# A change to a kernel

A Trainium2 kernel in Tile. Each change is traced through the code before it is run; then its result is given, and at the end why.

## The inputs

From the reference program:

~~~python
kernel_name = 'mk_gnn_ffn_d4_gnn_r16_cf23c2'
~~~

The reference program's inputs, by name, type and shape:

~~~text
x: float32 [625, 512]
src: int32 [10000]
dst: int32 [10000]
edge_weight: float32 [10000]
L0_gnn_W: float32 [512, 512]
L0_gnn_b: float32 [512]
L0_ffn_ln1_g: float32 [512]
L0_ffn_ln1_b: float32 [512]
L0_ffn_Wq: float32 [512, 512]
L0_ffn_bq: float32 [512]
L0_ffn_Wk: float32 [512, 512]
L0_ffn_bk: float32 [512]
L0_ffn_Wv: float32 [512, 512]
L0_ffn_bv: float32 [512]
L0_ffn_Wo: float32 [512, 512]
L0_ffn_bo: float32 [512]
L0_ffn_gate_W: float32 [512, 8]
L0_ffn_gate_b: float32 [8]
L0_ffn_W1: float32 [8, 512, 2048]
L0_ffn_b1: float32 [8, 2048]
L0_ffn_W2: float32 [8, 2048, 512]
L0_ffn_b2: float32 [8, 512]
L1_gnn_W: float32 [512, 512]
L1_gnn_b: float32 [512]
L1_ffn_ln_g: float32 [512]
L1_ffn_ln_b: float32 [512]
L1_ffn_wg_group: float32 [512, 4]
L1_ffn_wg_inner: float32 [4, 512, 8]
L1_ffn_W1: float32 [4, 8, 512, 128]
L1_ffn_b1: float32 [4, 8, 128]
L1_ffn_W2: float32 [4, 8, 128, 512]
L1_ffn_b2: float32 [4, 8, 512]
L1_ffn_gln_g: float32 [4, 512]
L1_ffn_gln_b: float32 [4, 512]
L2_gnn_gate_W: float32 [512, 4]
L2_gnn_gate_b: float32 [4]
L2_gnn_Wl: float32 [4, 2, 512, 512]
L2_gnn_bl: float32 [4, 2, 512]
L2_gnn_Wr: float32 [4, 2, 512, 512]
L2_ffn_W_ih: float32 [4, 2048, 512]
L2_ffn_W_hh: float32 [4, 2048, 512]
L2_ffn_b_ih: float32 [4, 2048]
L2_ffn_b_hh: float32 [4, 2048]
L2_ffn_W_sel: float32 [4, 1536]
L2_ffn_b_sel: float32 [4]
L3_gnn_W1: float32 [512, 1024]
L3_gnn_b1: float32 [1024]
L3_gnn_W2: float32 [1024, 512]
L3_gnn_b2: float32 [512]
L3_ffn_pos_w: float32 [512, 1, 3]
L3_ffn_pos_b: float32 [512]
L3_ffn_qkv_w: float32 [1536, 512]
L3_ffn_qkv_b: float32 [1536]
L3_ffn_wo_w: float32 [512, 512]
L3_ffn_wo_b: float32 [512]
~~~

## The kernel

This version passes the check below. Parts that the changes do not touch are left out, as marked.

~~~python
from contextlib import ExitStack
import concourse.bass as bass
import concourse.tile as tile
from concourse import mybir
from concourse.bass import ds
from concourse._compat import with_exitstack
F32 = mybir.dt.float32
F16 = mybir.dt.float16
BF16 = mybir.dt.bfloat16
I32 = mybir.dt.int32
U32 = mybir.dt.uint32
U16 = mybir.dt.uint16
# ... lines 13 to 15 left out
ET = mybir.EngineType
PSUM = bass.MemoryType.PSUM
DRAM = bass.MemoryType.DRAM
N, D, P, NT = 625, 512, 125, 5
KC = D // 128
HALVES = ((0, 313), (313, 312))
EDGES = 10000
EC = EDGES // P
CAP = 32
EPS = 1e-5
NEG = -3.0e38
FAR = -1.0e30
HEADS = 8
STEPS = 25
BLOCKS = N // STEPS
SLOTS = 128
# ... lines 32 to 37 stand in the diff
        nc = tc.nc
        pool = lambda name, bufs, **k: stack.enter_context(tc.tile_pool(name=name, bufs=bufs, **k))
        self.keep = pool("keep", 1)
        self.dram = pool("scratch", 1, space=DRAM)
        self.stack = stack
        self.open_mid("right")
        part = self.keep.tile([128, 1], F32, name="part")
        nc.gpsimd.iota(part, pattern=[[0, 1]], base=0, channel_multiplier=1,
                       allow_small_or_imprecise_dtypes=True)
        self.ident = self.keep.tile([128, 128], F32, name="ident")
        nc.vector.tensor_scalar(self.ident, self.iota[:, :128], part, None, op0=ALU.is_equal)
        self.ones = self.keep.tile([128, 128], F32, name="ones")
        nc.vector.memset(self.ones, 1.0)
        self.graph = {
            k: self.dram.tile([P, NT, N], F32, name=f"graph_{k}") for k in ("weighted", "mean", "sym")
        }
    def open_mid(self, side):
        self.outer, self.smalls, self.inner = (self.stack.enter_context(ExitStack()) for _ in range(3))
# ... lines 56 to 63 left out
    def weight(self, src, a, behind=None):
        t = self.weights.tile([128, 2048], F32, name="w")
        v = t.rearrange("p (a b) -> p a b", a=a)
        if behind is not None:
# ... lines 68 to 130 left out
    def feature_major(self, ps, dst, src, copy=None):
# ... lines 132 to 170 left out
    def aggregate_T(self, ps, dst, m, h):
        for f in range(KC):
            for i, (n0, w) in enumerate(HALVES):
                pa = ps.tile([128, 512], F32, name="pa")
# ... lines 175 to 178 left out
    def linear(self, out, xT, t, w, start=True, stop=True):
# ... lines 180 to 183 left out
    def linear_T(self, out, xT, n0, w, wt, c, start=True, stop=True):
# ... lines 185 to 188 left out
    def attention(self, qT, kT, v, wo, scale, topk, finish):
        nc, tc = self.nc, self.tc
        PAIRS = HEADS // 2
        turns = [(t, c) for t in range(NT) for c in range(PAIRS)]
        with ExitStack() as st:
            E = st.enter_context
            work = E(tc.tile_pool(name="att", bufs=2))
# ... lines 196 to 200 left out
            state = {}
# ... lines 202 to 246 left out
            def transposes(i, x):
                if not x:
                    state[i] = state[i], work.tile([P, 2, NT, P], F32, name="pT")
# ... lines 250 to 261 left out
            def pv(i):
                t, c = turns[i]
                _, pT = state.pop(i)
                if c == 0:
                    state["oT"] = work.tile([128, PAIRS, P], F32, name="oT")
# ... lines 267 to 305 left out
def graph_and_L0_gnn(C):
    nc, tc, I = C.nc, C.tc, C.ins
    W0, W1 = 512, N - 512
    with ExitStack() as st:
        E = st.enter_context
        pool = E(tc.tile_pool(name="g", bufs=1))
        T = lambda shape, name, dtype=F32: pool.tile(shape, dtype, name=name)
# ... lines 313 to 345 left out
        def sort(t):
# ... lines 347 to 363 left out
            def weights():
                half = lambda i, h: parts[:, t, i].bitcast(U16)[:, h::2]
# ... lines 366 to 379 left out
        bias = C.row_bcast(pool, I["L0_gnn_b"], D, "bias")
# ... lines 381 to 390 left out
        with ExitStack() as st2:
# ... lines 392 to 395 left out
            for t in range(NT):
# ... lines 397 to 401 left out
                for c in range(CAP):
                    hd = hot_dst(hot, where[:, t, 1, c:c + 1])
                    hs = one_hots(hot, where[:, t, 0, c:c + 1], [parts[:, t, k, c:c + 1] for k in range(3)], P)
                    for k in range(4):
                        i = min(k, 1)
                        first, last = c == 0 and k < 2, c == CAP - 1 and k in (0, 3)
# ... lines 408 to 456 left out
        ps = E(tc.tile_pool(name="g_ps2", bufs=3, space=PSUM))
        drow, inv, trow, srow = (T([P, N], k) for k in ("drow", "inv", "trow", "srow"))
        m, sym, m0 = (T([P, NT, N], k) for k in ("m", "sym", "m0"))
        xT = T([128, KC, N], "xT")
# ... lines 461 to 507 left out
        C.stats = C.small.tile([P, NT, 6], F32, name="ln_st")
# ... lines 509 to 518 left out
        for n0, w_ in HALVES:
# ... lines 520 to 537 left out
def L0_ffn(C):
    nc, tc, I = C.nc, C.tc, C.ins
    E8, FF = 8, 2048
    W = lambda name: I["L0_ffn_" + name]
    C.ahead = C.stack.enter_context(ExitStack())
    ahead = C.ahead.enter_context(tc.tile_pool(name="ahead", bufs=1))
    with ExitStack() as st:
# ... lines 545 to 549 left out
        loaded = {}
# ... lines 551 to 562 left out
        C.layernorm(xn, C.x, st=C.stats)
        t_tok = pool.tile([P, NT, D], F32, name="t_tok")
        with ExitStack() as st2:
            apool = st2.enter_context(tc.tile_pool(name="aa", bufs=1))
# ... lines 567 to 570 left out
                xT = apool.tile([128, KC, N], F32, name="xT")
# ... lines 572 to 614 left out
        with ExitStack() as st2:
            E2 = st2.enter_context
            rpool = E2(tc.tile_pool(name="a_r", bufs=1))
            R = lambda shape, name: rpool.tile(shape, F32, name=name)
# ... lines 619 to 626 left out
            to = rpool.tile([P, NT], U32, name="to")
# ... lines 628 to 640 left out
            G = rpool.tile([P, NT, E8 * SLOTS], BF16, name="G")
# ... lines 642 to 646 left out
            with tc.tile_pool(name="a_ps3", bufs=2, space=PSUM) as ps, tc.tile_pool(name="a_at", bufs=1) as work:
# ... lines 648 to 715 left out
            work = E2(tc.tile_pool(name="a_work", bufs=2))
            ps_h = E2(tc.tile_pool(name="a_ps_h", bufs=2, space=PSUM))
            ps_y = E2(tc.tile_pool(name="a_ps_y", bufs=1, space=PSUM))
            ps_o = E2(tc.tile_pool(name="a_ps_o", bufs=1, space=PSUM))
# ... lines 720 to 779 left out
def L0_late(C, pool, tT, sel):
    nc, tc = C.nc, C.tc
    E8 = 8
    W = lambda name: C.ins["L0_ffn_" + name]
    with ExitStack() as st:
# ... lines 785 to 795 left out
                po = ps.tile([P, D], F32, name="po")
# ... lines 797 to 801 left out
        ps_o = E(tc.tile_pool(name="al_ps_o", bufs=1, space=PSUM))
# ... lines 803 to 824 left out
    nc, tc, I = C.nc, C.tc, C.ins
# ... lines 826 to 828 left out
        ps = E(tc.tile_pool(name="b_ps", bufs=2, space=PSUM))
        bias = C.row_bcast(pool, I["L1_gnn_b"], D, "bias")
# ... lines 831 to 833 left out
        xT = pool.tile([128, KC, N], F32, name="xT")
# ... lines 835 to 850 left out
def L1_ffn(C):
    nc, tc, I = C.nc, C.tc, C.ins
    G, EX, NG = 4, 8, 5
    ALL, AT = G * EX, 10
    W = lambda name: I["L1_ffn_" + name]
    with ExitStack() as st:
        E = st.enter_context
        pool = E(tc.tile_pool(name="c", bufs=1))
        R = lambda shape, name: pool.tile(shape, F32, name=name)
        ring = E(tc.tile_pool(name="c_w", bufs=RING))
        parts = [(g, q, n) for g in range(G) for q in range(2) for n in ("W1", "W2")]
        loaded = {}
# ... lines 863 to 880 left out
        C.gate_w = C.small.tile([128, KC, 4], F32, name="gate_w", bufs=1)
# ... lines 882 to 889 left out
        lg = pool.tile([P, NT, NG, EX], F32, name="lg")
        nc.vector.memset(lg, FAR)
        part, offs, beyond = R([128, 1], "part"), R([P, NT, G, 2], "offs"), R([P, 2, NT], "beyond")
        small_iota = dict(allow_small_or_imprecise_dtypes=True)
        nc.gpsimd.iota(part, pattern=[[0, 1]], base=0, channel_multiplier=1, **small_iota)
# ... lines 895 to 903 left out
        before = R([P, P], "before")
# ... lines 905 to 914 left out
        to = pool.tile([P, 4, NT], U32, name="to")
# ... lines 916 to 918 left out
        def fetch(e):
            fetched[e] = at_pool.tile([SLOTS, D], F32, name="at_e")
            nc.gpsimd.indirect_dma_start(out=fetched[e], out_offset=None, in_=nodes[:, :],
                                         in_offset=bass.IndirectOffsetOnAxis(ap=who[:, e:e + 1], axis=0))
        with tc.tile_pool(name="c_ps", bufs=2, space=PSUM) as ps, tc.tile_pool(name="c_x", bufs=1) as xpool:
# ... lines 924 to 926 left out
            xT = xpool.tile([128, KC, N], F32, name="xT")
# ... lines 928 to 1012 left out
            late, lj, slot = R([P, 4, NT], "late"), R([P, 2, NT], "lj"), R([P, 4, NT], "slot")
# ... lines 1014 to 1030 left out
        work = E(tc.tile_pool(name="c_work", bufs=3))
        ps_t = E(tc.tile_pool(name="c_ps_t", bufs=2, space=PSUM))
        ps_h = E(tc.tile_pool(name="c_ps_h", bufs=2, space=PSUM))
        ps_y = E(tc.tile_pool(name="c_ps_y", bufs=2, space=PSUM))
        ps_g = E(tc.tile_pool(name="c_ps_g", bufs=2, space=PSUM))
        zb = [work.tile([P, NT, D], F32, name="zb", bufs=1), z]
        def inputs(i):
            t, what = divmod(i, 3)
            cols = slice(t * P, (t + 1) * P)
            po = ps_g.tile([P, D], F32, name="pg")
# ... lines 1041 to 1048 left out
        state = {}
        def places(e):
# ... lines 1051 to 1054 left out
            state[e] = work.tile([128, KC, SLOTS], F32, name="xg", bufs=2)
# ... lines 1056 to 1058 left out
        def first(e):
# ... lines 1060 to 1065 left out
            state[e] = work.tile([128, SLOTS], F32, name="hid")
# ... lines 1067 to 1122 left out
def L1_late(C, zT, tf, ss, b1, made):
    nc, tc = C.nc, C.tc
    G, EX = 4, 8
    W = lambda name: C.ins["L1_ffn_" + name]
    with ExitStack() as st:
# ... lines 1128 to 1136 left out
        ps_o = E(tc.tile_pool(name="cl_ps_o", bufs=2, space=PSUM))
        out = pool.tile([P, NT, D], F32, name="out")
        for g in range(G):
            nc.vector.memset(out, 0.0)
            for ex in range(EX):
# ... lines 1142 to 1150 left out
                for t in range(NT):
                    po = ps_o.tile([P, D], F32, name="po")
# ... lines 1153 to 1155 left out
def L2_gnn(C):
    nc, tc, I = C.nc, C.tc, C.ins
    EX = 4
    W = lambda name: I["L2_gnn_" + name]
    with ExitStack() as st:
# ... lines 1161 to 1165 left out
        xT = pool.tile([128, KC, N], F32, name="xT")
# ... lines 1167 to 1193 left out
        work = E(tc.tile_pool(name="d_work", bufs=2))
        ps_h = E(tc.tile_pool(name="d_ps_h", bufs=3, space=PSUM))
        ps_o = E(tc.tile_pool(name="d_ps_o", bufs=4, space=PSUM))
        for e in range(EX):
            wl, wr = (C.weight(W(n)[e, 0].rearrange("(k p) n -> p k n", p=128), KC) for n in ("Wl", "Wr"))
            hT = work.tile([128, KC, N], F32, name="hT")
            for c in range(KC):
                for n0, w in HALVES:
                    ph = ps_h.tile([128, 512], F32, name="ph")
                    C.linear_T(ph[:, :w], aT, n0, w, wl, c, stop=False)
                    C.linear_T(ph[:, :w], xT, n0, w, wr, c, start=False)
                    nc.scalar.activation(hT[:, c, n0:n0 + w], ph[:, :w], AF.Relu,
                                         bias=bl[:, e * 8 + c:e * 8 + c + 1])
# ... lines 1207 to 1209 left out
            for t in range(NT):
                po = ps_o.tile([P, D], F32, name="po")
                C.linear(po, hT, t, wl)
                C.copy(t, hw[:, t], po)
            for t in range(NT):
                po = ps_o.tile([P, D], F32, name="po")
                C.linear(po, hT, t, wr, stop=False)
                C.aggregate(po, m, t, hw, start=False)
                y = work.tile([P, D], F32, name="y")
                nc.vector.tensor_add(y, po, b1[:P])
                nc.scalar.activation(y, y, AF.Relu, scale=gate[:, t, e:e + 1])
# ... lines 1221 to 1223 left out
                    nc.vector.tensor_add(C.x[:, t], C.x[:, t], y)
                    C.seen(t)
def L2_ffn(C):
    nc, tc, I = C.nc, C.tc, C.ins
# ... lines 1228 to 1235 stand in the diff
        E = st.enter_context
        px = E(tc.tile_pool(name="e_px", bufs=1, space=PSUM))
        kept = [px.tile([P, D], F32, name=f"x{t}") for t in range(NT - 1)]
        st1 = E(ExitStack())
        pool = st1.enter_context(tc.tile_pool(name="e", bufs=1))
        wp = [pool.tile([128, KC, 3, 4, 3, 128], BF16, name=f"wp{e}") for e in range(S)]
        def load_whh(dst, e, g, s0, n):
            q = ORDER[g]
            nc.sync.dma_start(dst, W("WhhT")[:, e, s0:s0 + n, q * D:(q + 1) * D])
        def split(raw, e, g, s0, s):
            part = lambda i: wp[e][:, s0 + s, i, :, g].rearrange("p j (u r) -> p u j r", r=32)
# ... lines 1247 to 1249 left out
            nc.scalar.copy(part(0), left)
            nc.vector.tensor_tensor(left, left, part(0), ALU.subtract)
            nc.scalar.copy(part(1), left)
            nc.vector.tensor_tensor(part(2), left, part(1), ALU.subtract)
        halves = [(e, g, s0) for e in range(S) for g in range(3) for s0 in (0, 2)]
        with ExitStack() as st2:
            E2 = st2.enter_context
            p2 = E2(tc.tile_pool(name="e_in", bufs=1))
            xT = p2.tile([128, KC, N], F32, name="xT")
            x4d = C.dram.tile([P, D], F32, name="x4d")
            with tc.tile_pool(name="e_ps", bufs=2, space=PSUM) as ps:
                for t in range(NT - 1):
                    nc.scalar.copy(kept[t], C.x[:, t])
# ... lines 1263 to 1268 stand in the diff
            praw = st4.enter_context(tc.tile_pool(name="e_raw", bufs=2, side="right"))
            pgt = E2(tc.tile_pool(name="e_gt", bufs=2))
            st3 = E2(ExitStack())
            ps = st3.enter_context(tc.tile_pool(name="e_ps1", bufs=2, space=PSUM))
            wx = p2.tile([128, KC, 8], F32, name="wx")
            nc.scalar.dma_start(wx, W("WselT")[:, 8:12])
            wsel = pool.tile([128, 2, 4, 8], F32, name="wsel")
            nc.scalar.dma_start(wsel.rearrange("p a s e -> p (a s) e"), W("WselT")[:, 0:8])
            near = p2.tile([128, 2, 4, S], BF16, name="near")
            nc.vector.tensor_scalar_mul(near, wsel[:, :, :, :S], 0.5)
            nc.vector.tensor_scalar_mul(wsel[:, 1], wsel[:, 1], 0.5)
            b = praw.tile([64, 2, 128], F32, name="raw")
            for i, name in enumerate(("b_ih", "b_hh")):
                nc.scalar.dma_start(b[:, i], W(name))
            nc.vector.tensor_add(b[:, 0], b[:, 0], b[:, 1])
            bsel = p2.tile([128, 1], F32, name="bsel")
# ... lines 1285 to 1287 left out
            rl = pgt.tile([128, HALVES[0][1], 4], F32, name="gt").rearrange("p n c -> p (n c)")
            rows, less = rl[:S, :N + 1], rl[:S, N + 1:2 * N + 1]
            nc.vector.memset(rows[:, 0:1], 0.0)
            for n0, n in HALVES:
                pt = ps.tile([128, 512], F32, name="pt")
                for k in range(KC):
                    nc.tensor.matmul(pt[:S, :n], wx[:, k, :S], xT[:, k, n0:n0 + n], start=k == 0, stop=k == KC - 1)
                nc.vector.tensor_copy(rows[:, 1 + n0:1 + n0 + n], pt[:S, :n])
            nc.vector.scalar_tensor_tensor(less, rows[:, :N], -KEPT, rows[:, 1:], op0=ALU.mult, op1=ALU.add)
            spread = praw.tile([S, 128], F32, name="raw")
            nc.gpsimd.memset(spread, 0.0)
            for e in range(S):
                nc.vector.tensor_copy(spread[:, 32 * e:32 * e + S], C.ident[:S, :S])
            drive = p2.tile([128, N], BF16, name="drive")
            for n0, n in HALVES:
                pt = ps.tile([128, 512], F32, name="pt")
                nc.tensor.matmul(pt[:, :n], spread, less[:, n0:n0 + n], start=True, stop=True)
# ... lines 1305 to 1311 stand in the diff
            lx = pgt.tile([128, HALVES[0][1], 4], F32, name="gt").rearrange("p n c -> p (n c)")[:S, :N + 1]
            nc.vector.tensor_scalar(lx[:, :N], rows[:, 1:], bsel[:S], None, op0=ALU.add)
            nc.vector.memset(lx[:, 0:1], FAR)
            nc.vector.memset(lx[0:1, 0:1], 0.0)
            nc.vector.memset(lx[:, N:], 0.0)
            nc.scalar.dma_start(xl, lx)
# ... lines 1318 to 1320 left out
            ahead, wo = [], [None] * S
            def load(upto):
                while len(ahead) < upto:
                    turn = len(ahead)
                    if turn < 4 * S:
                        q = ORDER[TURNS[turn % 4]]
                        ahead.append(C.weight(W("WihT")[turn // 4, :, q * 512:(q + 1) * 512].rearrange("(k p) n -> p k n", p=128), KC))
                    else:
                        e = turn - 4 * S
                        wo[e] = C.weights.tile([128, 2048], F32, name="w").rearrange("p (k n) -> p k n", k=KC)
                        load_whh(wo[e], e, 3, 0, KC)
                        ahead.append(None)
            cell = p2.tile([128, N, 4], BF16, name="cell")
            def driven(g, gt, n0, n):
                c, x = cell[:, n0:n0 + n], gt[:, :n]
# ... lines 1336 to 1348 stand in the diff
                n = min(n, N - 1 - n0)
                for s in range(4):
                    nc.tensor.matmul(pg[at, :n], near[:, i, s], cell[:, n0:n0 + n, s], start=s == 0, stop=s == 3)
                to = drive[at, n0 + 1:n0 + 1 + n]
                nc.vector.tensor_tensor(to, pg[at, :n], to, ALU.add)
            def bases():
                base = pgt.tile([128, HALVES[0][1], 4], F32, name="gt").rearrange("p n c -> p (n c)")[:, :N + 1]
                nc.vector.tensor_scalar(base[:, :N], drive, bsel, None, op0=ALU.add)
                nc.vector.memset(base[:, N:], 0.0)
# ... lines 1358 to 1376 stand in the diff
                            for k in range(KC):
                                nc.tensor.matmul(pg[:, :n], w[:, k, s * 128:(s + 1) * 128], xT[:, k, n0:n0 + n],
                                                 start=k == 0, stop=k == KC - 1)
                            c = (e * 4 + q) * 4 + s
                            if s % 2:
                                nc.scalar.activation(gt[:, :n, s], pg[:, :n], AF.Identity, scale=2.0 if g == 2 else 1.0,
                                                     bias=(bias_2 if g == 2 else bias)[:, c:c + 1])
                            elif g == 2:
# ... lines 1385 to 1415 stand in the diff
        kept.append(C.x[:, NT - 1])
        with tc.tile_pool(name="e_ps4", bufs=3, space=PSUM) as ps:
            for t in range(NT):
                pt = ps.tile([P, D], F32, name="pt")
                for s in range(KC):
                    nc.tensor.transpose(pt[:, s * 128:(s + 1) * 128], hist[:, 1 + t * P:1 + (t + 1) * P, s], C.ident)
                if t < NT - 1:
                    nc.scalar.copy(C.x[:, t], kept[t])
                    kept[t] = C.x[:, t]
# ... lines 1425 to 1431 stand in the diff
    gxb = [t_([128, S * 4, STEPS, 4], f"gxb{i}") for i in range(2)]
    xlb = [t_([1, S, STEPS + 1], f"xlb{i}") for i in range(2)]
    xvb = [t_([S, S, STEPS + 1], f"xvb{i}") for i in range(2)]
    xrow = t_([1, 8], "xrow")
    gl, gm, gi = t_([S, 8], "gl"), t_([S, 8], "gm"), t_([S, 8], "gi", U32)
    left = t_([128, KC, 2 * GAP + 1], "left")
    hT, r1, r2 = (left[:, :, k * GAP] for k in range(3))
    upper = left.bitcast(BF16)[:, :, 1::2]
    col = t_([128, 16, 3 * GAP + 1], "col")
    ga, go = t_([128, 12], "ga"), t_([128, 4], "go")
    act4, so = t_([128, 4, 4], "act4"), t_([128, 4], "so")
    c2 = act4[:, 3]
    prod = t_([128, 2, 4], "prod")
# ... lines 1445 to 1457 stand in the diff
    ones = C.ones[0:1, 0:S]
    late = "g x a ta b tb ga ifg o to ao pr c so th".split()
    early = "lg mx ix gl gm gs h r hb".split()
    sem = {k: nc.alloc_semaphore(f"lstm_{k}") for k in late + early}
    nums = [getattr(v, "num", v) for v in sem.values()]
    assert nums == list(range(nums[0], nums[0] + len(nums))), nums
    late, early = range(nums[0], nums[len(late)]), range(nums[len(late)], nums[-1] + 1)
# ... lines 1465 to 1488 stand in the diff
                    pool.wait_ge(sem["lg"], 1)
                    pool.sem_clear(late)
                    for k in ("go", "ga0", "cl"):
                        pool.sem_inc(sem[k])
                    pool.wait_ge(sem["ga"], 1)
                    pool.sem_clear(early)
# ... lines 1495 to 1510 stand in the diff
                    m.then_inc(sem["lg"])
                def gates(e, out, gs, k):
                    s, i = divmod(k, 3)
                    for j in range(4):
                        m = pe.matmul(out[32 * j:32 * j + 2 * GAP + 1], upper[:, s],
                                      wp[e][:, s, i, j, gs[0]:gs[1]].rearrange("p g n -> p (g n)"), start=k == 0, stop=k == 11,
                                      skip_group_check=True)
                        yield m
                def opened(e, ss):
                    for s in ss:
                        for j in range(4):
                            m = pe.matmul(po[32 * j:32 * j + 1].rearrange("p (u r) -> p u r", r=32), left[:, s, 0:1],
                                          wo[e][:, s].rearrange("p (u j r) -> p j u r", u=4, j=4)[:, j],
                                          start=s == 0, stop=s == KC - 1, skip_group_check=True)
                    return m
                def tree(reg, k, to):
                    pe.br_lt(reg, 2, on_true=name(k + "01"), on_false=name(k + "23"))
                    with body(k + "01"):
                        pe.br_lt(reg, 1, on_true=name(to(0)), on_false=name(to(1)))
                    yield
                    with body(k + "23"):
                        pe.br_lt(reg, 3, on_true=name(to(2)), on_false=name(to(3)))
                    yield
                def guessed(e):
                    with body(f"guess{e}"):
                        logits()
                        pe.br(name(f"first{e}"))
                    with body(f"first{e}"):
                        opened(e, (0,))
                        pe.wait_ge(sem["hb"], 1)
                        for k in range(10):
                            list(gates(e, pa, (0, 2), k))
                        pe.wait_ge(sem["ix"], 1)
                        pe.reg_load(cell, ix[0:1, 0:1])
                        pe.br_eq(cell, e, on_true=name(f"rest{e}"), on_false=name("missed"))
                    with body(f"rest{e}"):
                        pe.wait_ge(sem["cl"], 1).then_inc(sem["cl"], -1)
                        for k in (10, 11):
                            ms = list(gates(e, pa, (0, 2), k))
                        ms[-1].then_inc(sem["a"])
# ... lines 1551 to 1578 stand in the diff
                    if u == STEPS - 1 and b < BLOCKS - 2:
                        m.then_inc(free[b % 2][1])
                    act.wait_ge(sem["ga"], 2)
                    act.activation(act4[:, 0:3].rearrange("p g s -> p (g s)"), ga, AF.Tanh, scale=0.5).then_inc(sem["ifg"])
                    act.wait_ge(sem["ao"], 1)
# ... lines 1584 to 1589 stand in the diff
                dve.memset(gi.bitcast(F32), 0.0).then_inc(sem["g"])
                dve.tensor_copy(xrow[:, :S], xlb[0][:, :, 0]).then_inc(sem["x"])
                dve.memset(c2, 0.0).then_inc(sem["c"])
                dve.memset(so, 0.0).then_inc(sem["so"])
                wait("so")
# ... lines 1595 to 1601 stand in the diff
                        dve.tensor_tensor(hT, th, so, ALU.mult).then_inc(sem["h"])
                        wait("h")
                        dve.tensor_tensor(r1, hT, upper[:, :, 0], ALU.subtract).then_inc(sem["r"])
                        wait("r")
                        dve.tensor_tensor(r2, r1, upper[:, :, GAP], ALU.subtract).then_inc(sem["hb"])
                        wait("lg")
                        dve.max(mx, lg).then_inc(sem["mx"])
                        dve.scalar_tensor_tensor(gl[:, :S], lg[:, :S], KEPT, xvb[b % 2][:, :, ds(u + 1, 1)].rearrange("p i u -> p (i u)"),
                                                 op0=ALU.mult, op1=ALU.add).then_inc(sem["gl"])
                        wait("mx")
                        dve.max_index(ix, mx, lg).then_inc(sem["ix"])
# ... lines 1613 to 1618 left out
                        cell = nc.values_load(ix[0:1, 0:1], engines=(ET.DVE,), min_val=0, max_val=S - 1,
                                              skip_runtime_bounds_check_because="the argmax of four")
                        dve.tensor_copy(col[:, :, 3 * GAP], gxs[:, ds(cell, 1), :, ds(u, 1), :].rearrange("p a g u c -> p (a g) (u c)")
# ... lines 1622 to 1624 left out
                        dve.transpose(col[:, :8, :32], pa.rearrange("p (b r) -> p b r", r=32)).then_inc(sem["ta"])
# ... lines 1626 to 1628 left out
                        dve.transpose(col[:, 8:12, :32], pb.rearrange("p (b r) -> p b r", r=32)).then_inc(sem["tb"])
# ... lines 1630 to 1632 left out
                        dve.transpose(col[:, 12:, :32], po.rearrange("p (s r) -> p s r", r=32)).then_inc(sem["to"])
                        wait("ce").then_inc(sem["ce"], -1)
                        wait("ifg")
                        dve.scalar_tensor_tensor(prod, act4[:, 0:2], 1.0, act4[:, 2:4], op0=ALU.add, op1=ALU.mult
                                                 ).then_inc(sem["pr"])
                        wait("to")
                        dve.tensor_tensor(go, col[:, 12:, 0], col[:, 12:, 3 * GAP], ALU.add).then_inc(sem["ao"])
                        wait("pr")
                        dve.scalar_tensor_tensor(c2, prod[:, 1], 0.5, prod[:, 0], op0=ALU.mult, op1=ALU.add
                                                 ).then_inc(sem["c"])
                    if b < BLOCKS - 2:
                        dve.sem_inc(free[b % 2][0])
# ... lines 1645 to 1651 stand in the diff
    W = lambda name: I["L3_gnn_" + name]
    K2 = 8
    with ExitStack() as st:
        E = st.enter_context
        pool = E(tc.tile_pool(name="f", bufs=1))
        ps = E(tc.tile_pool(name="f_ps", bufs=2, space=PSUM))
# ... lines 1658 to 1660 left out
        part = lambda n, j: (W(n)[:, j * 512:(j + 1) * 512] if n == "W1" else W(n)[j * 512:(j + 1) * 512, :]
                             ).rearrange("(k p) n -> p k n", p=128)
        w1 = [C.weight(part("W1", j), KC, xn[0:1, NT - 1, 0:1]) for j in range(2)]
        w2 = [C.weight(part("W2", 0), KC, xn[0:1, NT - 1, 0:1])]
# ... lines 1665 to 1669 left out
        for j in range(2):
            for c in range(4):
                for n0, w in HALVES:
                    ph = ps.tile([128, 512], F32, name="pa")
                    C.linear_T(ph[:, :w], aT, n0, w, w1[j], c)
                    nc.scalar.activation(hT[:, j * 4 + c, n0:n0 + w], ph[:, :w], AF.Relu,
                                         bias=b1[:, j * 4 + c:j * 4 + c + 1])
        w2.append(C.weight(part("W2", 1), KC))
        hw = pool.tile([P, NT, D], F32, name="hw")
        for t in range(NT):
            po = ps.tile([P, D], F32, name="po")
            C.linear(po, hT[:, 0:4], t, w2[0], stop=False)
            C.linear(po, hT[:, 4:8], t, w2[1], start=False)
            C.copy(t, hw[:, t], po)
        for t in range(NT):
            po = ps.tile([P, D], F32, name="po")
            C.aggregate(po, m, t, hw)
            y = pool.tile([P, D], F32, name="y", bufs=2)
            nc.vector.tensor_add(y, po, b2[:P])
            nc.vector.scalar_tensor_tensor(C.x[:, t], y, 0.0, C.x[:, t], op0=ALU.max, op1=ALU.add)
            C.seen(t)
def L3_ffn(C):
    nc, tc, I = C.nc, C.tc, C.ins
    W = lambda name: I["L3_ffn_" + name]
    with ExitStack() as st:
# ... lines 1695 to 1699 left out
        with tc.tile_pool(name="h_ps", bufs=2, space=PSUM) as ps:
# ... lines 1701 to 1705 left out
            xT = pool.tile([128, KC, N], F32, name="xT")
# ... lines 1707 to 1709 left out
            pb = C.columns(pool, ps, W("pos_b").rearrange("(k p) -> k p", p=128), KC, "pb")
# ... lines 1711 to 1720 left out
            for j, dst in enumerate((qT, kT)):
                w = C.weight(W("qkv_wT")[:, j * 512:(j + 1) * 512].rearrange("(k p) n -> p k n", p=128), KC)
                for c in range(KC):
                    for n0, n in HALVES:
                        pq = ps.tile([128, 512], F32, name="pq")
                        C.linear_T(pq[:, :n], yT, n0, n, w, c)
                        nc.scalar.activation(dst[:, c, n0:n0 + n], pq[:, :n], AF.Identity,
                                             bias=col[:, j * 4 + c:j * 4 + c + 1])
# ... lines 1729 to 1736 left out
        def finish(t, out):
            for half in range(2):
                part = C.x[:, t, half * 256:(half + 1) * 256]
# ... lines 1740 to 1745 left out
    C = Ctx(tc, ins, out, ctx)
    for phase in PHASES:
        phase(C)
def laid_out(inputs):
    import numpy as np
    a = {k: np.asarray(v) for k, v in inputs.items()}
    put = lambda name, v: a.__setitem__(name, np.ascontiguousarray(v))
# ... lines 1753 to 1781 left out
~~~

## The check

Each version is built for the chip and then run in the instruction-level simulator with its race detector on. The run must end, and the outputs must be finite and agree with the reference within bounds. A version can fail by a data race, a semaphore race, a deadlock, NaN or inf, wrong values, a read of memory that it has not written, or a refusal by the build. The simulator fills memory that was never written with NaN and refuses most reads of bytes that still belong to an earlier tile. Tile gives a tile its slot at its first write; tiles of one tag take their slots in the order in which the code first writes them, while other ready work may be reordered; a deadlock over slots is found when the kernel is built. The race detector takes semaphore waits and drains, with what follows from them, as order. Queue order serves between TensorE's matmuls and transposes, except in the row-tile case below; on another engine it does not order a compute instruction's write after an earlier compute instruction's read, whatever the distance. It also counts as data races, when nothing orders them, two engines on one PSUM bank and 32-partition quadrant, reads included; two matmuls from different row tiles of one tiling mode into one bank and quadrant; and two Pool instructions in which different Q7 cores both read or both write the same 16 partitions, the cores being counted from each operand's start partition. A wait on an engine's compute instruction covers its earlier compute instructions. Most reads of SBUF or PSUM bytes last written under another tensor's name are refused, padding included.

## Change 1, to the kernel above

~~~diff
--- before.py
+++ after.py
@@ -32,6 +32,9 @@
 RING = 6
 GAP = 11
 KEPT = 0.45
+BEFORE = 7 * STEPS
+BEHIND = (N - BEFORE) // 3
+LATER = tuple((c, e, g, s, k) for c in range(3) for e in range(4) for g in (1, 3) for s in range(KC) for k in range(KC))
 class Ctx:
     def __init__(self, tc, ins, out, stack):
         self.tc, self.nc, self.ins, self.out = tc, tc.nc, ins, out
@@ -1228,8 +1231,9 @@
     S = 4
     W = lambda name: I["L2_ffn_" + name]
     ORDER = (0, 1, 3, 2)
-    TURNS = (0, 2, 3, 1)
+    TURNS = (0, 2, 1, 3)
     gx = C.dram.tile([S, 4, 128, N * 4], F32, name="gx")
+    xTd = C.dram.tile([KC, 128, N], F32, name="xTd")
     xl = C.dram.tile([S, N + 1], F32, name="xl")
     xv = C.dram.tile([S, S, N + 1], F32, name="xv")
     with ExitStack() as st:
@@ -1263,6 +1267,7 @@
                 nc.scalar.dma_start(x4d, C.x[:, NT - 1])
                 C.normed(C.x)
                 C.feature_major(ps, xT, C.x)
+            nc.sync.dma_start(xTd.rearrange("k p n -> p k n"), xT)
             C.inner.close()
             C.smalls.close()
             st4 = E(ExitStack())
@@ -1305,7 +1310,7 @@
                 nc.vector.tensor_copy(drive[:, n0:n0 + n], pt[:, :n])
             pt = ps.tile([128, 512], F32, name="pt")
             nc.tensor.transpose(pt[:, :64], b[:, 0], C.ident[:64, :64])
-            bias = p2.tile([128, 64], F32, name="bias")
+            bias = pool.tile([128, 64], F32, name="bias")
             nc.vector.tensor_copy(bias, pt[:, :64])
             bias_2 = p2.tile([128, 64], F32, name="bias_2")
             nc.vector.tensor_scalar_mul(bias_2, bias, 2.0)
@@ -1336,13 +1341,11 @@
                 if g == 0:
                     nc.scalar.activation(c, x, AF.Tanh, scale=0.5)
                     return
-                if g == 3:
-                    nc.scalar.activation(c, c, AF.Tanh, scale=0.5)
                 nc.scalar.activation(x, x, AF.Tanh, scale=0.5)
-                if g == 2:
-                    nc.vector.scalar_tensor_tensor(c, c, 1.0, x, op0=ALU.add, op1=ALU.mult)
-                else:
-                    nc.vector.scalar_tensor_tensor(c, x, 1.0, c, op0=ALU.add, op1=ALU.mult)
+                nc.vector.scalar_tensor_tensor(c, c, 1.0, x, op0=ALU.add, op1=ALU.mult)
+            def bent(n0, n):
+                c = cell[:, n0:n0 + n]
+                nc.scalar.activation(c, c, AF.Tanh, scale=0.5)
             def share(e, i, n0, n):
                 pg = ps.tile([128, 512], F32, name="pg")
                 at = slice(32 * e, 32 * e + S)
@@ -1358,19 +1361,29 @@
                 for e in range(S):
                     nc.scalar.dma_start(xv[e], base[32 * e:32 * e + S])
             waiting = []
+            def turned():
+                nonlocal waiting
+                due, waiting = waiting, []
+                for f, *then in due:
+                    f()
+                    if then:
+                        waiting.append(tuple(then))
+            taken = 0
             load(1)
             for e in range(S):
                 for r, g in enumerate(TURNS):
                     q = ORDER[g]
                     turn = e * 4 + r
                     w = ahead[turn]
+                    whole = g in (0, 2)
                     pieces = []
-                    for half in halves[turn * 2:turn * 2 + 2]:
+                    for half in halves[taken:taken + (3 if whole else 1)]:
                         raw = praw.tile([128, 2, D], F32, name="raw")
                         load_whh(raw, *half, 2)
                         pieces += [(raw, *half, s) for s in range(2)]
+                    taken += len(pieces) // 2
                     load(turn + 3)
-                    for n0, n in HALVES:
+                    for n0, n in HALVES if whole else ((0, BEFORE),):
                         gt = pgt.tile([128, HALVES[0][1], 4], F32, name="gt")
                         for s in range(4):
                             pg = ps.tile([128, 512], F32, name="pg")
@@ -1385,31 +1398,31 @@
                                 nc.vector.tensor_scalar(gt[:, :n, s], pg[:, :n], bias[:, c:c + 1], 2.0, op0=ALU.add, op1=ALU.mult)
                             else:
                                 nc.vector.tensor_scalar(gt[:, :n, s], pg[:, :n], bias[:, c:c + 1], None, op0=ALU.add)
-                            if s % 2 and pieces:
+                            if pieces and (s % 2 or (whole and s)):
                                 split(*pieces.pop(0))
-                            if s == 2:
-                                due, waiting = waiting, []
-                                for f, then in due:
-                                    f()
-                                    waiting += then
-                        part = {2: 1, 3: 0}.get(g)
-                        then = [] if part is None else [(lambda a=(e, part, n0, n): share(*a), [(bases, [])] if n0 and turn == 4 * S - 2 else [])]
-                        if g != 1:
-                            waiting.append((lambda a=(g, gt, n0, n): driven(*a), then))
+                            if s == 2 or (not whole and s != 1 and e == S - 1):
+                                turned()
+                        if g == 0:
+                            waiting.append((lambda a=(g, gt, n0, n): driven(*a),))
+                        elif whole:
+                            waiting.append((lambda a=(g, gt, n0, n): driven(*a), lambda a=(e, 1, n0, n): share(*a),
+                                            lambda a=(n0, n): bent(*a), lambda a=(e, 0, n0, n): share(*a))
+                                           + ((bases,) if e == S - 1 and n0 else ()))
                         nc.sync.dma_start(gx[e, g, :, n0 * 4:(n0 + n) * 4], gt[:, :n].rearrange("p n c -> p (n c)"))
-                    if len(halves) == 2 * turn + 2:
+                    assert not pieces
+                    if taken == len(halves) and wo[3] is None:
                         st4.close()
                         last = E(tc.tile_pool(name="e_wo", bufs=1, side="right"))
                         wo[3] = last.tile([128, KC, D], F32, name="wo3")
                         load_whh(wo[3], 3, 3, 0, KC)
-            for f, _ in waiting:
-                f()
+            while waiting:
+                turned()
             load(4 * S + 3)
             outer = C.outer
         hist = E(tc.tile_pool(name="e_hist2", bufs=1, side="right")).tile([128, N + 1, KC], F32, name="hist")
         state = st1.enter_context(tc.tile_pool(name="e_state", bufs=1))
         with tc.tile_pool(name="e_ps3", bufs=1, space=PSUM) as ps:
-            recurrence(C, state, ps, wp, wo, wsel, gx, xl, xv, hist)
+            recurrence(C, state, ps, wp, wo, wsel, gx, xl, xv, hist, xTd, W("WihT"), bias, ORDER)
         st1.close()
         C.open_mid("left")
         nc.sync.dma_start(C.x[:, NT - 1], x4d)
@@ -1425,7 +1438,7 @@
                 nc.vector.tensor_add(C.x[:, t], kept[t], pt)
                 C.seen(t)
     outer.close()
-def recurrence(C, pool, ps, wp, wo, wsel, gx, xl, xv, hist):
+def recurrence(C, pool, ps, wp, wo, wsel, gx, xl, xv, hist, xTd, wih, bias, order):
     nc, tc = C.nc, C.tc
     S = 4
     t_ = lambda shape, name, dtype=F32: pool.tile(shape, dtype, name=name)
@@ -1445,13 +1458,16 @@
     th = t_([128, 4], "th")
     mx, ix = t_([S, 8], "mx"), t_([S, 8], "ix", U32)
     pa = ps.tile([128, 256], F32, name="pa")
-    pb = ps.tile([128, 128], F32, name="pb")
+    pbl = ps.tile([128, 256], F32, name="pb")
+    pb, lg = pbl[:, :128], pbl[0:S, 128:136]
     po = ps.tile([128, 128], F32, name="po")
-    spare = ps.tile([128, 512], F32, name="spare")
-    lg = spare[0:S, 0:8]
+    acc = ps.tile([128, 512], F32, name="acc")
+    later = acc[:, :BEHIND]
+    wslot, xslot = t_([128, 128], "wslot"), t_([128, BEHIND], "xslot")
+    stage = t_([128, BEHIND, 4], "stage")
     nc.vector.memset(left, 0.0)
     nc.vector.memset(act4, 0.0)
-    for t in (pa, pb, po):
+    for t in (pa, pbl, po, acc):
         nc.vector.memset(t, 0.0)
     nc.vector.memset(xrow, FAR)
     nc.vector.memset(gl, FAR)
@@ -1465,24 +1481,64 @@
     for k in ("cl", "go", "ga0", "ce"):
         sem[k] = nc.alloc_semaphore(f"lstm_{k}")
     loaded = [nc.alloc_semaphore(f"lstm_dma{i}") for i in range(2)]
+    slot, used, out, kept = (nc.alloc_semaphore(f"lstm_{k}") for k in ("slot", "used", "out", "kept"))
     free = [[nc.alloc_semaphore(f"lstm_free_{k}{i}") for k in ("dve", "act")] for i in range(2)]
     def fetch(b):
-        return (nc.sync.dma_start(gxb[b % 2].rearrange("p a u c -> p a (u c)"),
-                                  gx[:, :, :, b * STEPS * 4:(b + 1) * STEPS * 4].rearrange("s q p f -> p (s q) f")),
-                nc.sync.dma_start(xvb[b % 2], xv[:, :, b * STEPS:(b + 1) * STEPS + 1]),
-                nc.sync.dma_start(xlb[b % 2], xl[:, b * STEPS:(b + 1) * STEPS + 1].rearrange("(o i) n -> o i n", o=1)))
-    fetch(0)
+        for a in (0, 2):
+            yield nc.sync.dma_start(gxb[b % 2][:, 4 * a:4 * a + 8].rearrange("p a u c -> p a (u c)"),
+                                    gx[a:a + 2, :, :, b * STEPS * 4:(b + 1) * STEPS * 4].rearrange("s q p f -> p (s q) f"))
+        yield nc.sync.dma_start(xvb[b % 2], xv[:, :, b * STEPS:(b + 1) * STEPS + 1])
+        yield nc.sync.dma_start(xlb[b % 2], xl[:, b * STEPS:(b + 1) * STEPS + 1].rearrange("(o i) n -> o i n", o=1))
+    list(fetch(0))
     nc.scalar.activation(th[0:1, 0:1], C.ones[0:1, 0:1], AF.Tanh)
     with tc.tile_critical():
         with nc.Block() as block:
             @block.sync
             def _(sync):
-                for b in range(1, BLOCKS):
+                def block_of(b):
                     if b >= 2:
                         for f in free[b % 2]:
                             sync.wait_ge(f, b // 2)
+                    if b * STEPS >= BEFORE:
+                        sync.wait_ge(kept, 32 * 8 * ((b * STEPS - BEFORE) // BEHIND + 1))
                     for d in fetch(b):
                         d.then_inc(loaded[b % 2], 16)
+                        yield
+                def bring(j):
+                    c, e, g, s, k = LATER[j]
+                    q = order[g]
+                    nc.sync.dma_start(wslot, wih[e, k * 128:(k + 1) * 128, q * 512 + s * 128:q * 512 + (s + 1) * 128]).then_inc(slot, 16)
+                    n0 = BEFORE + c * BEHIND
+                    nc.sync.dma_start(xslot, xTd[k, :, n0:n0 + BEHIND]).then_inc(slot, 16)
+                def put(j):
+                    c, e, g, s, k = LATER[j]
+                    n0 = BEFORE + c * BEHIND
+                    for p in (0, 64):
+                        nc.sync.dma_start(gx[e, g, p:p + 64, n0 * 4:(n0 + BEHIND) * 4],
+                                          stage[p:p + 64].rearrange("p n c -> p (n c)")).then_inc(kept, 16)
+                        yield
+                bring(0)
+                sync.sem_inc(slot, 34)
+                after = list(block_of(1)) and []
+                for n in range(len(LATER)):
+                    sync.wait_ge(used, n + 1)
+                    if n + 1 < len(LATER):
+                        bring(n + 1)
+                    b, u = divmod(n, STEPS)
+                    if u == 1 and b:
+                        after.append(block_of(b + 1))
+                    if after and next(after[0], True):
+                        after.pop(0)
+                    if n % 4 == 3:
+                        sync.wait_ge(out, (n + 1) // 4)
+                    if n % 16 == 15:
+                        after.insert(0, put(n))
+                    if n + 1 < len(LATER):
+                        sync.sem_inc(slot)
+                for a in after:
+                    list(a)
+                for b in range((len(LATER) - 2) // STEPS + 2, BLOCKS):
+                    list(block_of(b))
             @block.gpsimd
             def _(pool):
                 with pool.Fori(0, N):
@@ -1495,16 +1551,17 @@
                     pool.sem_inc(sem["ce"])
             @block.tensor
             def _(pe):
-                name = lambda k: f"lstm_pe_{k}"
+                loop = 0
+                name = lambda k: f"lstm_pe{loop}_{k}"
                 body = lambda k: nc.body(name(k), valid_engines=[ET.PE])
                 cell = pe.alloc_register("lstm_cell")
                 guess = pe.alloc_register("lstm_guess")
                 def logits():
-                    pe.wait_ge(sem["x"], 1)
-                    pe.matmul(lg, ones, xrow, start=True, stop=False)
                     pe.wait_ge(sem["c"], 1)
                     for s in range(KC):
-                        pe.matmul(lg, c2[:, s:s + 1].to_broadcast([128, S]), wsel[:, 1, s], start=False, stop=False)
+                        pe.matmul(lg, c2[:, s:s + 1].to_broadcast([128, S]), wsel[:, 1, s], start=s == 0, stop=False)
+                    pe.wait_ge(sem["x"], 1)
+                    pe.matmul(lg, ones, xrow, start=False, stop=False)
                     pe.wait_ge(sem["h"], 1)
                     for s in range(KC):
                         m = pe.matmul(lg, hT[:, s:s + 1].to_broadcast([128, S]), wsel[:, 0, s], start=False, stop=s == KC - 1)
@@ -1551,28 +1608,36 @@
                         for k in range(12):
                             ms = list(gates(e, pb, (2, 3), k))
                         ms[-1].then_inc(sem["b"])
-                        opened(e, range(1, KC)).then_inc(sem["o"])
-                        pe.matmul(spare[:, 128:384], C.ident, wo[0][:, 0, :256], start=True, stop=True)
+                        if loop:
+                            opened(e, range(1, KC)).then_inc(sem["o"])
+                            pe.matmul(acc[:, :256], C.ident, wo[0][:, 0, :256], start=True, stop=True)
+                        else:
+                            opened(e, (1,))
+                            pe.sem_inc(slot, -33)
+                            opened(e, (2, 3)).then_inc(sem["o"])
+                            pe.wait_ge(slot, 33)
+                            pe.matmul(later, wslot, xslot, start=False, stop=True, skip_group_check=True).then_inc(used)
                         pe.wait_ge(sem["g"], 1)
                         pe.reg_load(guess, gi[e:e + 1, 0:1])
                         pe.br(name("next"))
                 pe.wait_ge(sem["g"], 1)
                 pe.reg_load(guess, gi[0:1, 0:1])
-                with pe.Fori(0, N):
-                    for half in enumerate(tree(guess, "guess", lambda e: f"guess{e}")):
-                        for e in (2 * half[0], 2 * half[0] + 1):
-                            guessed(e)
-                    with body("missed"):
-                        again = tree(cell, "again", lambda e: f"first{e}")
+                for loop, turns in enumerate((len(LATER), N - len(LATER))):
+                    with pe.Fori(0, turns):
+                        for half in enumerate(tree(guess, "guess", lambda e: f"guess{e}")):
+                            for e in (2 * half[0], 2 * half[0] + 1):
+                                guessed(e)
+                        with body("missed"):
+                            again = tree(cell, "again", lambda e: f"first{e}")
+                            next(again)
                         next(again)
-                    next(again)
-                    nc.switch_bb(name("next"))
+                        nc.switch_bb(name("next"))
             @block.scalar
             def _(act):
                 for n in range(N):
                     b, u = divmod(n, STEPS)
                     if b and not u:
-                        act.wait_ge(loaded[b % 2], 48 * ((b + 1) // 2))
+                        act.wait_ge(loaded[b % 2], 64 * ((b + 1) // 2))
                     act.wait_ge(sem["ga0"], 1).then_inc(sem["ga0"], -1)
                     act.copy(xrow[:, :S], xlb[b % 2][:, :, u + 1]).then_inc(sem["x"])
                     m = act.copy(hist[:, n], hT)
@@ -1584,6 +1649,14 @@
                     act.activation(so, go, AF.Sigmoid).then_inc(sem["so"])
                     act.wait_ge(sem["c"], 1)
                     act.activation(th, c2, AF.Tanh, scale=0.5).then_inc(sem["th"])
+                    if n < len(LATER) and n % 4 == 3:
+                        c, e, g, s, k = LATER[n]
+                        if n >= 16 and s == 0:
+                            act.wait_ge(kept, 32 * (n // 16))
+                        act.wait_ge(used, n + 1)
+                        q = (e * 4 + order[g]) * 4 + s
+                        act.activation(stage[:, :, s], later, AF.Identity, bias=bias[:, q:q + 1])
+                        act.activation(later, C.ones[:, 0:1].to_broadcast([128, BEHIND]), AF.Copy, scale=0.0).then_inc(out)
             @block.vector
             def _(dve):
                 wait = lambda k, n=1: dve.wait_ge(sem[k], n)
@@ -1595,7 +1668,7 @@
                 dve.memset(th, 0.0).then_inc(sem["th"])
                 for b in range(BLOCKS):
                     if b:
-                        dve.wait_ge(loaded[b % 2], 48 * ((b + 1) // 2))
+                        dve.wait_ge(loaded[b % 2], 64 * ((b + 1) // 2))
                     gxs = gxb[b % 2].rearrange("p (e g) u c -> p e g u c", e=S)
                     with dve.Fori(0, STEPS) as u:
                         wait("th")
@@ -1645,7 +1718,7 @@
                 wait("th")
                 dve.tensor_tensor(hist[:, N], th, so, ALU.mult)
         nc.gpsimd.drain()
-        for k in list(sem.values()) + loaded + free[0] + free[1]:
+        for k in list(sem.values()) + loaded + free[0] + free[1] + [slot, used, out, kept]:
             nc.gpsimd.sem_clear(k)
 def L3_gnn(C):
     nc, tc, I = C.nc, C.tc, C.ins
~~~

### Trace

1. Hunks in order.
 - Constants: BEFORE = 175, BEHIND = 150, LATER has 3·4·2·4·4 = 384 entries.
 - L2_ffn: TURNS becomes (0, 2, 1, 3), DRAM tile `xTd` is added and filled, and `bias` moves to pool "e".
 - `driven` loses its g = 3 part, of which only the tanh of `c` goes to `bent`; `turned` runs the waiting chains; `taken` counts the raw halves; g = 1 and 3 are computed only for columns 0..174.
 - `recurrence` gets `xTd`, `WihT`, `bias` and the order.
 - PSUM: `lg` moves into the bank of `pb`, and `spare` becomes `acc` with `later = acc[:, :150]`. New SBUF: `wslot`, `xslot`, `stage`.
 - Semaphores `slot, used, out, kept` are new; `loaded` rises by 64 per block.
 - Sync gets `bring`, `put` and `block_of`; PE gets two loops; ACT gets a tail every fourth step.

2. Raw halves. Each e takes 3 + 3 + 1 + 1 = 8. There are 24 halves, so `taken` is 24 at the end of e = 2, and e = 3 takes empty slices. A whole turn has 6 pieces and 2·3 split places (s = 1, 2, 3); a short turn has 2 pieces and 2 places. `assert not pieces` holds. `wo[3] is None` makes the closing branch run once. The third `raw` of a whole turn waits for a slot, freed by splits on ScalarE and VectorE; those need only loads issued earlier, so no cycle appears.

3. PSUM count: four `kept` banks plus pa, pbl, po, acc make 8, which fits. The new state tiles take 512 + 600 + 2400 bytes per partition; the total cannot be formed from the printed lines.

4. Is `lg` in the bank of `pb` a collision? VectorE reads `lg` for mx, gl and ix. PE writes `pb` only after `pe.wait_ge(sem["ix"], 1)`, which covers those three reads. In the other direction, `logits` now waits on "c" first, and the VectorE instruction that raises "c" comes after the transpose of `pb`. The start on s == 0 clears written-bits of a bank whose `pb` was already read. The printed accesses close; lines 1613 to 1618 are left out.

5. Semaphore `slot`. Start: two DMAs give 32, and `sem_inc(slot, 34)` makes 66. PE subtracts 33, then waits for 33: the value is 1 + 32, so both DMAs must have landed. Step 1: 33 − 33 + 32 + 1 = 33, reached only after sync's last increment. Sync raises it after `wait_ge(out, ...)` when n % 4 == 3, so inside loop 0 the next matmul on `later` follows ACT's zeroing. The last refill is for n = 383.

6. Semaphores `kept` and `loaded`. A `put` gives 32. Step 15 inserts put(15), whose DMAs go out in trips 16 and 17; ACT waits for 32 at n = 19 before rewriting `stage`. Block 7 starts at trip 151 and needs 256, complete after put(127). Block 13 starts at trip 301 and needs 512, complete after put(255). Block 19 comes after the loop and needs 768 = 24·32. block_of(16) starts at 376, and the tail begins at 382 // 25 + 2 = 17. `loaded` is 64 per block in both waiters. No hang here.

7. Accumulation. `acc` is memset to 0 and every matmul on `later` has start=False. Per the Trainium skill's PSUM page, a zero seed is right whether the written-bit is set (adds to 0) or clear (overwrites). After four k's, ACT reads and writes zeros again. The values are sound if the order holds.

8. The ACT tail at n = 3. `act.wait_ge(used, n + 1)` orders the PE write before the read. Then come
 `act.activation(stage[:, :, s], later, AF.Identity, ...)`
 `act.activation(later, C.ones[:, 0:1].to_broadcast([128, BEHIND]), AF.Copy, scale=0.0).then_inc(out)`.
 The first reads 150 columns of `acc`, the second writes those same columns. Does anything order the write after the read? Neither a wait nor a drain stands between them, and the first raises no semaphore at all. The block is inside `tile_critical`, where semaphores are written by hand. The check states that queue order on an engine other than TensorE does not order a write after an earlier read, whatever the distance. The VectorE code guards the same shape: `prod` reads `act4[:, 2:4]`, and `wait("pr")` precedes the write of `c2`. So this is an unordered read and write of the same PSUM bytes, on every run, first at n = 3.

9. The boundary of the loops. At n = 383 ACT reads and zeroes `later` after `used` reaches 384. PE's step 384 is in loop 1 and issues `pe.matmul(acc[:, :256], ...)`. Which of its waits covers ACT's tail?
 - "x": raised by the xrow copy at the start of ACT's trip 383, before the tail.
 - "c": from VectorE, before the tail too.
 - "h" and "hb": follow "th" of trip 383, raised before the tail.
 - "ix": follows "lg" of step 384.
 - "cl": raised by Pool after "lg".
 - `slot` and `out`: not waited in loop 1, and the final `sem_inc(slot)` is skipped for n + 1 = 384.
 So PE's write to bank `acc`, columns 0..149, is unordered against ACT's read and write of them. This is a second data race, also a two-engine bank conflict.

10. Remaining operands. `later` is fp32, so the ScalarE write to PSUM has a 4-byte dtype. `bias[:, q:q + 1]` is a [128, 1] pointer, and `bias` now lives in pool "e", which st1 keeps open until after the recurrence. `xTd` is written from `xT` through Tile before the critical section. `gx` columns 175 and up for g = 1, 3 are written by `put` before the blocks that read them. `wslot` and `xslot` are rewritten only after `used`, which PE raises on completing the matmul.

11. Weighing. Counts, slots and values close. Two orders are missing: the read and rewrite of `later` on ScalarE (from step 3, on every schedule) and PE's first `acc` matmul of loop 1. The ScalarE pair is met first. The forecast is a data race.

Verdict before the run: it fails with a data race (chance of passing: 7 in 100).

### Result

The version failed with a semaphore race.

~~~text
SemaphoreRace: PE (I-19701) decrements semaphore 130:lstm_slot from 66 to 33 but is not ordered with SP (I-17711), SP (I-17712), SP (I-17713): it can find less than the 33 it removes, which takes it below 0.
~~~

## Trying a fix

PE's decrement of `lstm_slot` is not ordered with SP I-17711 to I-17713, likely the two DMAs of `bring(0)` and `sync.sem_inc(slot, 34)`: 16 + 16 + 34 = 66. The change's `pe.sem_inc(slot, -33)` removes 33 with no wait on those increments; `pe.wait_ge(slot, 33)` comes only afterwards. Later steps repeat this with the refill. The repair must wait for every increment that it removes: start at 33 and subtract 33 on the wait itself, as "cl" does. Each refill then follows `used`. No other printed decrement lacks its wait. Trace steps 8 and 9 also hold: ACT rewrites `later` without a wait after reading it, and loop 1 writes `acc` without one after ACT's last tail. Counting both activations on `out` orders each.

~~~diff
--- before.py
+++ after.py
@@ -1519,5 +1519,5 @@
                         yield
                 bring(0)
-                sync.sem_inc(slot, 34)
+                sync.sem_inc(slot)
                 after = list(block_of(1)) and []
                 for n in range(len(LATER)):
@@ -1531,5 +1531,5 @@
                         after.pop(0)
                     if n % 4 == 3:
-                        sync.wait_ge(out, (n + 1) // 4)
+                        sync.wait_ge(out, (n + 1) // 2)
                     if n % 16 == 15:
                         after.insert(0, put(n))
@@ -1613,8 +1613,6 @@
                             pe.matmul(acc[:, :256], C.ident, wo[0][:, 0, :256], start=True, stop=True)
                         else:
-                            opened(e, (1,))
-                            pe.sem_inc(slot, -33)
-                            opened(e, (2, 3)).then_inc(sem["o"])
-                            pe.wait_ge(slot, 33)
+                            opened(e, range(1, KC)).then_inc(sem["o"])
+                            pe.wait_ge(slot, 33).then_inc(slot, -33)
                             pe.matmul(later, wslot, xslot, start=False, stop=True, skip_group_check=True).then_inc(used)
                         pe.wait_ge(sem["g"], 1)
@@ -1624,4 +1622,6 @@
                 pe.reg_load(guess, gi[0:1, 0:1])
                 for loop, turns in enumerate((len(LATER), N - len(LATER))):
+                    if loop:
+                        pe.wait_ge(out, len(LATER) // 2)
                     with pe.Fori(0, turns):
                         for half in enumerate(tree(guess, "guess", lambda e: f"guess{e}")):
@@ -1656,5 +1656,6 @@
                         act.wait_ge(used, n + 1)
                         q = (e * 4 + order[g]) * 4 + s
-                        act.activation(stage[:, :, s], later, AF.Identity, bias=bias[:, q:q + 1])
+                        act.activation(stage[:, :, s], later, AF.Identity, bias=bias[:, q:q + 1]).then_inc(out)
+                        act.wait_ge(out, (n + 1) // 2 - 1)
                         act.activation(later, C.ones[:, 0:1].to_broadcast([128, BEHIND]), AF.Copy, scale=0.0).then_inc(out)
             @block.vector
~~~

Each wait now counts all 33 increments before removing them, and SP refills only after `used`, so `slot` stays between 0 and 33. `out` rises by two per four steps: ACT waits for the odd count, SP for the even one, and PE for 192 before loop 1. ACT's last tail needs nothing from step 384, so no cycle appears. Risks are faults behind left-out lines, the SBUF total, or an ordering the first message hid. Chance of passing: 77 in 100.

The patched version passed the check.

The pass confirms the `slot`, ScalarE and loop-boundary edits together; none ran alone, nor was the patched version run on a chip. The fault is cured and the feature kept; ScalarE's zeroing now waits for its read, and PE waits once before loop 1. "Later steps repeat this" is false: the previous trip's wait had shown 33. "must wait for every increment that it removes" is too strong: 33 already ordered before the decrement suffice. The printed lines show no other place to mend.

## Why change 1 failed

The rule comes from the message: a decrement must be ordered after enough increments to cover what it removes. A wait that stands after the subtraction gives the subtraction no order. PE's waits before the first decrement ("g", "x", "c", "h", "hb", "ix", "cl") lead back to VectorE and Pool, and none leads to `slot`. Before the change there was no such semaphore to drain.

On a chip, SP's increments would probably land long before PE gets there, but nothing guarantees it.

The trace in hindsight. Step 5 went wrong: "`sem_inc(slot, 34)` makes 66. PE subtracts 33, then waits for 33". It added up totals as though SP always ran first. Listing the waits on PE before `pe.sem_inc(slot, -33)` in the first trip would have shown none that follows SP's increments of `slot`. The closing "Counts, slots and values close" and "Two orders are missing" rested on that; "No hang here" in step 6 concerns `kept` and `loaded` and is not touched by it.

Step 11 ranked the ScalarE pair at n = 3 first, although the decrement is reached in trip 0.

Steps 8 and 9 named further gaps that hold by the check's stated rules; the failing run did not report them. The patched version has neither. It gives the read of `later` a `.then_inc(out)` and waits for `(n + 1) // 2 - 1` before zeroing. It also makes PE wait for `len(LATER) // 2` = 192 = 96 · 2 before the second loop. A version with only the `slot` repair was not run. For step 9, the Trainium skill's PSUM page makes a real overlap of the two engines on one bank and quadrant a hardware error.

To carry over. When one engine subtracts from a semaphore that another raises, check at each subtraction, the first trip's included, that enough increments are ordered before it to cover it and all earlier subtractions. The order may come from a wait on that semaphore, from a chain through others, or from the engine's own additions; a correct sum proves no order.
